# Building the edge-type one-hot on ScalarE over 96 partitions, with its scratch, its semaphores and its consumers

A Trainium2 kernel in raw Bass, reviewed for correctness before it was run.

## The reference

~~~python
import numpy as np
import jax
import jax.numpy as jnp
def _softmax(x, axis=-1):
    return jax.nn.softmax(x, axis=axis)
def _gelu(x):
    return jax.nn.gelu(x, approximate=True)
def _silu(x):
    return jax.nn.silu(x)
def _sigmoid(x):
    return jax.nn.sigmoid(x)
def _layernorm(x, axis=-1, eps=1e-05):
    m = jnp.mean(x, axis=axis, keepdims=True)
    v = jnp.var(x, axis=axis, keepdims=True)
    return (x - m) / jnp.sqrt(v + eps)
def _scatter_add(tgt, idx, src, axis=0):
    return tgt.at[idx].add(src)
def _segment_sum(src, seg, n):
    return jax.ops.segment_sum(src, seg, n)
kernel_name = 'mk_gnn_resnorm_d2_gnn_r8_7613c3'
def setup_inputs(seed: int=0):
    np.random.seed(seed)
    _w = jnp.asarray
    def _rec_inputs():
        import jax
        import jax.numpy as jnp
        _gk = jax.random.key(seed)
        x = -0.0009044 + 1 * jax.random.normal(jax.random.fold_in(_gk, 1), (12500, 32), jnp.float32)
        _s = jax.random.randint(jax.random.fold_in(_gk, 2), (100000,), 0, 12500, jnp.int32)
        _d = jax.random.randint(jax.random.fold_in(_gk, 3), (100000,), 0, 12500, jnp.int32)
        _loop = jnp.arange(12500, dtype=jnp.int32)
        src = jnp.concatenate([_s, _d, _loop])
        dst = jnp.concatenate([_d, _s, _loop])
        _o = jnp.argsort(dst, stable=True)
        src = src[_o]
        dst = dst[_o]
        edge_attr_32 = 0.000196303 + 1.00016 * jax.random.normal(jax.random.fold_in(_gk, 12), (212500, 32), jnp.float32)
        edge_type_86 = jax.random.randint(jax.random.fold_in(_gk, 14), (212500,), 0, 86, jnp.int32)
        return (x, src, dst, edge_attr_32, edge_type_86)
    x, src, dst, edge_attr_32, edge_type_86 = _rec_inputs()
    def _L0_gnn_setup():
        import jax, jax.numpy as jnp
        import numpy as np
        N_NODES = 6250
        N_EDGES = 100000
        X_DIM = 32
        E_DIM = 32
        HID = 64
        OUT = 32
        key = jax.random.key(seed)
        ks = jax.random.split(key, 6)
        x = jax.random.normal(ks[0], (N_NODES, X_DIM), dtype=jnp.float32)
        edge_index = jax.random.randint(ks[1], (2, N_EDGES), 0, N_NODES, dtype=jnp.int64)
        edge_attr = jax.random.normal(ks[2], (N_EDGES, E_DIM), dtype=jnp.float32)
        in_dim = 2 * X_DIM + E_DIM
        W1 = jax.random.normal(ks[3], (in_dim, HID), dtype=jnp.float32) * (1.0 / np.sqrt(in_dim))
        b1 = jnp.zeros((HID,), dtype=jnp.float32)
        W2 = jax.random.normal(ks[4], (HID, OUT), dtype=jnp.float32) * (1.0 / np.sqrt(HID))
        b2 = jnp.zeros((OUT,), dtype=jnp.float32)
        return {'x': x, 'edge_index': edge_index, 'edge_attr': edge_attr, 'W1': W1, 'b1': b1, 'W2': W2, 'b2': b2}
    _L0_gnn_all = _L0_gnn_setup()
    _L0_gnn_in = {k: v for k, v in _L0_gnn_all.items() if k in ('W1', 'b1', 'W2', 'b2')}
    del _L0_gnn_all
    def _L1_gnn_setup():
        import jax, jax.numpy as jnp
        import numpy as np
        N_NODES = 6250
        N_EDGES = 100000
        INP_DIM = 32
        OUT_DIM = 32
        ATTN_DIM = 32
        NUM_RELS = 86
        NUM_BASES = 16
        GAMMA = 0.0
        key = jax.random.key(seed)
        ks = jax.random.split(key, 12)
        return {'h': jax.random.normal(ks[0], (N_NODES, INP_DIM), jnp.float32), 'weight': jax.random.normal(ks[1], (NUM_BASES, INP_DIM, OUT_DIM), jnp.float32), 'w_comp': jax.random.normal(ks[2], (NUM_RELS, NUM_BASES), jnp.float32), 'self_loop_weight': jax.random.normal(ks[3], (INP_DIM, OUT_DIM), jnp.float32), 'A1_w': jax.random.normal(ks[4], (ATTN_DIM, INP_DIM), jnp.float32), 'A1_b': jax.random.normal(ks[5], (ATTN_DIM,), jnp.float32), 'A2_w': jax.random.normal(ks[6], (ATTN_DIM, INP_DIM), jnp.float32), 'A2_b': jax.random.normal(ks[7], (ATTN_DIM,), jnp.float32), 'rel_emb': jax.random.normal(ks[8], (NUM_RELS, ATTN_DIM), jnp.float32), 'src': jax.random.randint(ks[9], (N_EDGES,), 0, N_NODES, jnp.int32), 'dst': jax.random.randint(ks[10], (N_EDGES,), 0, N_NODES, jnp.int32), 'etype': jax.random.randint(ks[11], (N_EDGES,), 0, NUM_RELS, jnp.int32)}
    _L1_gnn_all = _L1_gnn_setup()
    _L1_gnn_in = {k: v for k, v in _L1_gnn_all.items() if k in ('weight', 'w_comp', 'self_loop_weight', 'A1_w', 'A1_b', 'A2_w', 'A2_b', 'rel_emb')}
    del _L1_gnn_all
    return {'x': x, 'src': src, 'dst': dst, 'edge_attr_32': edge_attr_32, 'edge_type_86': edge_type_86, 'L0_gnn_W1': _L0_gnn_in['W1'], 'L0_gnn_b1': _L0_gnn_in['b1'], 'L0_gnn_W2': _L0_gnn_in['W2'], 'L0_gnn_b2': _L0_gnn_in['b2'], 'L1_gnn_weight': _L1_gnn_in['weight'], 'L1_gnn_w_comp': _L1_gnn_in['w_comp'], 'L1_gnn_self_loop_weight': _L1_gnn_in['self_loop_weight'], 'L1_gnn_A1_w': _L1_gnn_in['A1_w'], 'L1_gnn_A1_b': _L1_gnn_in['A1_b'], 'L1_gnn_A2_w': _L1_gnn_in['A2_w'], 'L1_gnn_A2_b': _L1_gnn_in['A2_b'], 'L1_gnn_rel_emb': _L1_gnn_in['rel_emb']}
def reference(x, src, dst, edge_attr_32, edge_type_86, L0_gnn_W1, L0_gnn_b1, L0_gnn_W2, L0_gnn_b2, L1_gnn_weight, L1_gnn_w_comp, L1_gnn_self_loop_weight, L1_gnn_A1_w, L1_gnn_A1_b, L1_gnn_A2_w, L1_gnn_A2_b, L1_gnn_rel_emb):
    import jax
    import jax.numpy as jnp
    def _L0_gnn_ref(x, edge_index, edge_attr, W1, b1, W2, b2):
        import jax, jax.numpy as jnp
        import numpy as np
        N_NODES = 6250
        N_EDGES = 100000
        X_DIM = 32
        E_DIM = 32
        HID = 64
        OUT = 32
        num_nodes = x.shape[0]
        rol, col = (edge_index[0], edge_index[1])
        e_feat = jnp.concatenate([x[rol], x[col], edge_attr], axis=-1)
        h = jax.nn.relu(e_feat @ W1 + b1)
        v = h @ W2 + b2
        x_cand = jax.ops.segment_max(v, col, num_segments=num_nodes)
        return jnp.maximum(x_cand, x[:, -v.shape[-1]:])
    def _L1_gnn_ref(h, weight, w_comp, self_loop_weight, A1_w, A1_b, A2_w, A2_b, rel_emb, src, dst, etype):
        import jax, jax.numpy as jnp
        import numpy as np
        N_NODES = 6250
        N_EDGES = 100000
        INP_DIM = 32
        OUT_DIM = 32
        ATTN_DIM = 32
        NUM_RELS = 86
        NUM_BASES = 16
        GAMMA = 0.0
        E = src.shape[0]
        N = h.shape[0]
        x = h[src]
        y = h[dst]
        c = w_comp[etype]
        xb = jnp.einsum('ei,bio->ebo', x, weight)
        msg = jnp.einsum('eb,ebo->eo', c, xb)
        x_hat = x @ A1_w.T + A1_b
        y_hat = y @ A2_w.T + A2_b + rel_emb[etype]
        scale = jnp.sqrt(jnp.asarray(INP_DIM, h.dtype))
        a = jnp.tanh(jax.nn.relu(jnp.sum(x_hat * y_hat, axis=-1) / scale))
        a = jnp.where(a > GAMMA, a, jnp.zeros_like(a))
        nei = jax.ops.segment_sum(a[:, None] * msg, dst, num_segments=N)
        last_e = jax.ops.segment_max(jnp.arange(E, dtype=jnp.int32), dst, num_segments=N)
        last_e = jnp.clip(last_e, 0, E - 1)
        curr = h[src[last_e]] @ self_loop_weight
        in_deg = jax.ops.segment_sum(jnp.ones((E,), h.dtype), dst, num_segments=N)
        h_new = jnp.where((in_deg > 0)[:, None], nei + curr, jnp.zeros_like(nei))
        return jax.nn.relu(h_new)
    edge_index = jnp.stack([src, dst])
    x = _layernorm(x + _L0_gnn_ref(x, edge_index, edge_attr_32, L0_gnn_W1, L0_gnn_b1, L0_gnn_W2, L0_gnn_b2), axis=-1)
    x = _layernorm(x + _L1_gnn_ref(x, L1_gnn_weight, L1_gnn_w_comp, L1_gnn_self_loop_weight, L1_gnn_A1_w, L1_gnn_A1_b, L1_gnn_A2_w, L1_gnn_A2_b, L1_gnn_rel_emb, src, dst, edge_type_86), axis=-1)
    return x
_drawn_inputs = setup_inputs
def setup_inputs(seed=0):
    import zlib
    import numpy as np
    out = dict(_drawn_inputs(seed))
    spreads = {'L0_gnn_b1': (0.0, 0.1), 'L0_gnn_b2': (0.0, 0.1)}
    factors = {}
    for name, (base, spread) in spreads.items():
        noise = np.random.default_rng([zlib.crc32(name.encode()), seed]).standard_normal(out[name].shape)
        drawn = base * np.exp(spread * noise) if base else spread * noise
        out[name] = jnp.asarray(drawn.astype(out[name].dtype))
    for name, factor in factors.items():
        out[name] = (out[name] * factor).astype(out[name].dtype)
    return out
~~~

## The kernel before

This version passed the check below.

Parts that the change does not touch are left out, as marked.

~~~python
from contextlib import ExitStack
import numpy as np
import concourse.bass as bass
from concourse import mybir
P = 128
N_NODES, N_EDGES = 12500, 212500
F = 32
HID = 64
BASES = 16
STREAMS = 4
LEN = 512
TILES = LEN // P
SLOTS = STREAMS * TILES
STEPS = -(-N_EDGES // (STREAMS * LEN))
STEPS += -STEPS % 8
STREAM = STEPS * LEN
EDGES = STREAMS * STREAM
ROW = EDGES // P
NODE_COLS = -(-N_NODES // P)
NODES = P * NODE_COLS
CHUNK = 14
CHUNKS = NODE_COLS // CHUNK
GROUPS = [(a, min(a + 4, CHUNK)) for a in range(0, CHUNK, 4)]
SHIFT = 16384
SEARCH = 11
SEARCHES = (NODE_COLS + 1) // SEARCH
EARLY_COLS = 5 * SEARCH - 1
COUNTS_ALONE = 8
HALVES = [(0, 1024), (1024, ROW)]
PARTS = 3
KCH = BASES // 4
BIG = 3.0e38
EPS = 1e-5
PRE = 8
AHEAD = 4
HOT = 3
HOTS = (2, 3, 3, 3)
EARLY1 = 2
EARLY_TILES = EARLY1 * SLOTS - 4
FIRST_HOT1 = 6
LAST_HOT1 = STEPS - 2
FEW_HOT = STEPS - 5
PIECES = {1: (2, 4), 2: (5, 8), 3: (7, 12)}
HOTS1 = (1,)
PIECES1 = {1: (0, 0, 6, 11, 11, 16, 21)}
PICK = 14
CLASSES = NODES // (PICK * P)
HOT_COLS = STEPS * HOT
CLASS_COLS = HOT_COLS + EARLY_TILES
C_BANK = [(2, 3, 6)[n % 3] for n in range(SLOTS - 1)] + [3]
C_FREE = [max(m for m in range(-SLOTS, n) if C_BANK[m % SLOTS] == C_BANK[n]) + 1 for n in range(SLOTS)]
G_BUFS = 8
BURST = 4
STEP_WORK = 26
PICK_WORK = PARTS * CLASSES
SLACK0 = 120
SLACK1 = 3
ZERO = 2 * ROW
N_ZERO = EDGES * F // (P * ZERO)
LATE = 2 * STREAMS * LEN + G_BUFS * LEN + 2 * STREAMS * LEN
LATE = max(LATE, ZERO + 3 * ROW + ROW + 1 + (NODE_COLS + 1) * P // 2)
fp32, fp16, bf16, i32 = mybir.dt.float32, mybir.dt.float16, mybir.dt.bfloat16, mybir.dt.int32
ALU = mybir.AluOpType
ACT = mybir.ActivationFunctionType
AX = mybir.AxisListType
def bc(ap, shape, axis):
    return ap.unsqueeze(axis).broadcast_to(shape)
class Step:
    def __init__(self, unroll, i, off):
        self.unroll, self.i, self.off = unroll, i, off
        self.known = isinstance(i, int)
        self.at = i * unroll + off
    def plus(self, n):
        return Step(self.unroll, self.i, self.off + n)
    def slot(self, n):
# ... lines 76 to 111 left out
def build(nc, t):
    ctx = ExitStack()
    with ctx:
        def sb(name, shape, dt=fp32):
            return ctx.enter_context(nc.sbuf_tensor(name, shape, dt))
        def dram(name, shape, dt=fp32):
            return nc.dram_tensor(name, shape, dt, kind="Internal").ap()
        def sem(name):
            return ctx.enter_context(nc.semaphore(name))
        keep_dram = dram("keep_dram", [EDGES], bf16)
        type_dram = dram("type_dram", [EDGES], bf16)
        spread = dram("spread", [EDGES + NODES, F])
        max_rows = dram("max_rows", [EDGES, F])
        sum_rows = dram("sum_rows", [EDGES, 2 * F])
        h_dram = dram("h_dram", [NODES, F])
        xs_dram = [dram(f"xs_dram{u}", [P, LEN]) for u in range(2)]
        y_dram = dram("y_dram", [NODES, F])
        class_dram = dram("class_dram", [STEPS * HOT * P], fp16)
        early_dram = dram("early_dram", [EARLY_TILES * P], fp16)
        onehot_dram = dram("onehot_dram", [STEPS * P, STREAMS * LEN], bf16)
        hot_dram = dram("hot_dram", [STEPS * P, max(HOTS1) * CLASSES * P], bf16)
        ident = sb("ident", [P, P])
        w1 = sb("w1", [P, 3, P])
        w2 = sb("w2", [P, 2, HID])
        b1 = sb("b1", [P, 1])
        b2 = sb("b2", [P, F])
        a1w = sb("a1w", [P, P])
        a1b = sb("a1b", [P, 1])
        a2w = sb("a2w", [P, P])
# ... lines 141 to 147 left out
        rest2 = sb("rest2", [P, F + BASES])
        rel_parts = sb("rel_parts", [P, PARTS, F + BASES], bf16)
        comp_lhs = sb("comp_lhs", [P, 64], bf16)
        row_id = sb("row_id", [P, 1])
        node_half = sb("node_half", [P, NODE_COLS + 1])
        spare_id = sb("spare_id", [P, NODE_COLS])
# ... lines 154 to 162 left out
        type_i = early[:, 2 * ROW:3 * ROW].bitcast(i32)
        keep_b = early[:, 3 * ROW:3 * ROW + ROW // 2].bitcast(bf16)
        type_b = early[:, 3 * ROW + ROW // 2:4 * ROW].bitcast(bf16)
        sel_f = early[:, 4 * ROW:4 * ROW + 2 * KCH * P].rearrange("p (k n) -> p k n", n=P)
        head = sb("head", [P, 1], i32)
# ... lines 168 to 202 left out
        xg1 = rows_in[:, 0:2 * SLOTS * F].rearrange("p (u k f) -> p u k f", u=2, f=F)
        xs = rows_in[:, 2 * SLOTS * F:2 * SLOTS * F + 2 * LEN].rearrange("p (u n) -> p u n", u=2)
        hot1_room = rows_in[:, 2 * SLOTS * F + 2 * LEN:].bitcast(bf16)
        def hot1(s):
            n = hot1_count(s.at)
            start = s.slot(2) * max(HOTS1) * CLASSES * P
            return hot1_room[:, start:start + n * CLASSES * P].rearrange("p (c t n) -> p c t n", c=CLASSES, t=n)
        ea = sb("ea", [P, 2, LEN])
        sp_in = sb("sp_in", [P, 2, SLOTS, F])
        keep = sb("keep", [P, 4, LEN], bf16)
        fresh = sb("fresh", [P, 2, LEN], bf16)
        xt = sb("xt", [P, 2, LEN])
        dt_ = sb("dt_", [P, 2, LEN])
        hid = sb("hid", [P, 2, 2, LEN])
        scan = sb("scan", [P, 2, LEN])
        hot_f, div_f = (hid[:, :, :, :].rearrange("p u q n -> p (u q n)")[:, 2 * CLASS_COLS * k:2 * CLASS_COLS * (k + 1)]
                        for k in range(2))
# ... lines 220 to 223 left out
        out0 = sb("out0", [P, 2, SLOTS, F])
        late = sb("late", [P, LATE])
        at = [0]
        def part(n):
            at[0] += n
            return late[:, at[0] - n:at[0]]
        x4 = part(2 * STREAMS * LEN).rearrange("p (u g n) -> p u g n", u=2, g=STREAMS)
        prod = part(G_BUFS * LEN).rearrange("p (b n) -> p b n", b=G_BUFS)
        types = part(STREAMS * LEN).bitcast(bf16).rearrange("p (u g n) -> p u g n", u=2, g=STREAMS)
        onehot = part(STREAMS * LEN).bitcast(bf16).rearrange("p (u g n) -> p u g n", u=2, g=STREAMS)
        out1_all = early[:, 3 * NODE_COLS * F - 4 * SLOTS * 2 * F:].rearrange("p (u k f) -> p u k f", u=4, k=SLOTS)
        out1 = [out1_all[:, (u + 1) % 4] for u in range(4)]
        at[0] = 0
        zero = part(ZERO)
        lift = part(ROW)
        lift_parts = part(ROW + 1).bitcast(bf16).rearrange("p (c n) -> p c n", c=2)
        below = part((NODE_COLS + 1) * P // 2).bitcast(bf16).rearrange("p (t n) -> p t n", n=P)
        counted = part(ROW).bitcast(bf16).rearrange("p (u n) -> p u n", u=2)
        block_i = part(ROW).bitcast(i32)
        at[0] = 0
# ... lines 244 to 246 left out
        class_hot = [room[:, 0:half_hot].bitcast(bf16).rearrange("p (c t n) -> p c t n", t=HOT, c=CLASSES)
                     for room in (block_i.bitcast(fp32), lift)]
        x_parts = early[:, 0:PARTS * NODE_COLS * F // 2].bitcast(bf16).rearrange(
            "p (c q n) -> p c q n", c=CLASSES, q=PARTS)
        x_rest = node_b[:, :, :].rearrange("p t f -> p (t f)"), node_c[:, :, :].rearrange("p t f -> p (t f)")
        at[0] = 2 * STREAMS * LEN
        h_rest = part(2 * PICK * F).rearrange("p (k n) -> p k n", k=2)
        early_in = part(TILES * P).bitcast(fp16).rearrange("p (u j n) -> p u j n", u=2, j=TILES)
        early_hot = part(CLASSES * P).bitcast(bf16).rearrange("p (u c n) -> p u c n", u=2, c=CLASSES)
        early_picks = part(2 * PICK * F).rearrange("p (u f h) -> p u f h", u=2, h=PICK)
        at[0] = (2 * STREAMS + G_BUFS + 2 * STREAMS) * LEN
        h_low = part(NODE_COLS * F // 2).bitcast(bf16).rearrange("p (c n) -> p c n", c=CLASSES)
        picks1 = part(max(HOTS1) * PICK * F).rearrange("p (t f h) -> p t f h", f=F, h=PICK)
# ... lines 260 to 264 left out
        def lanes_last(tile):
            return tile.rearrange("p (f k) -> p k f", f=F)
        comp = sb("comp", [P, 2, 2, LEN], bf16)
        query, score = (hid[:, 0, k, :] for k in range(2))
        weight = xt
        node_t = hid[:, 1, 1, :]
        psum = ctx.enter_context(nc.psum_tensor("psum", [P, 8, 512], fp32))
# ... lines 272 to 279 left out
        early_bank = [bank[2 + u][:, 0:PICK * F] for u in range(2)]
        loaded = sem("loaded")
        heads_in = sem("heads_in")
        search_in = sem("search_in")
        edges_in = sem("edges_in")
        filled = sem("filled")
        zeroed = sem("zeroed")
        parted = sem("parted")
        prepared = sem("prepared")
        prep_out = sem("prep_out")
        lifted = sem("lifted")
        below_ready = sem("below_ready")
        fetched = [sem(f"fetched{u}") for u in range(2)]
        dve_counted = sem("dve_counted")
        act_counted = sem("act_counted")
        rows_read = sem("rows_read")
        placed = sem("placed")
        x_spread = sem("x_spread")
        ends_in = sem("ends_in")
# ... lines 299 to 310 left out
        y_ready = sem("y_ready")
        picked = sem("picked")
        added = sem("added")
        h_out = sem("h_out")
        y_out = sem("y_out")
        y_spread = sem("y_spread")
        result_out = sem("result_out")
        idx_in = [[sem(f"idx_in{n}_{u}") for u in range((PRE, 2)[n])] for n in range(2)]
        ea_in = [sem(f"ea_in{u}") for u in range(2)]
        types_in = [sem(f"types_in{u}") for u in range(2)]
        spread_in = [[sem(f"spread_in{n}_{u}") for u in range(2)] for n in range(2)]
        keep_in = [[sem(f"keep_in{n}_{u}") for u in range(4)] for n in range(2)]
        gathered = [[sem(f"gathered{n}_{u}") for u in range((PRE, 2)[n])] for n in range(2)]
        stored = [[sem(f"stored{n}_{u}") for u in range((2, 4)[n])] for n in range(2)]
        x_turned = [sem(f"x_turned{n}") for n in range(2)]
        x_ready = [sem(f"x_ready{n}") for n in range(2)]
        s_turned = [sem(f"s_turned{n}") for n in range(2)]
        d_ready = [sem(f"d_ready{n}") for n in range(2)]
        scanned = [sem(f"scanned{n}") for n in range(2)]
# ... lines 330 to 334 left out
        v_done = sem("v_done")
        onehot_ready = sem("onehot_ready")
        onehot_out = [sem(f"onehot_out{u}") for u in range(2)]
        onehot_in = [sem(f"onehot_in{u}") for u in range(2)]
        comp_done = sem("comp_done")
# ... lines 340 to 375 left out
        N_CONST = 16
        N_SEARCH = 8
# ... lines 378 to 407 left out
        spread_heads = spread[0:STREAMS, :]
        max_v = max_rows.rearrange("(s p k) f -> s p k f", s=STEPS, p=P)
        sum_v = sum_rows.rearrange("(s p k) f -> s p k f", s=STEPS, p=P)
        keep_v = keep_dram.rearrange("(g s n) -> s g n", g=STREAMS, s=STEPS)
        type_v = type_dram.rearrange("(g s n) -> s g n", g=STREAMS, s=STEPS)
        ea_v = t["edge_t"].rearrange("p (s n) -> s p n", s=STEPS)
        idx_v = t["src_t"]
        class_v = class_dram.rearrange("(s n) -> s n", s=STEPS)
        hot_v = hot_dram.rearrange("(s p) n -> s p n", p=P)
        onehot_v = onehot_dram.rearrange("(s p) n -> s p n", p=P)
        h_nodes = h_dram.rearrange("(p t) f -> p t f", p=P)
        y_nodes = y_dram.rearrange("(p t) f -> p t f", p=P)
        full = N_NODES // NODE_COLS
        tail = N_NODES - full * NODE_COLS
        out_full = t["out"][0:full * NODE_COLS, :].rearrange("(p t) f -> p t f", p=full)
        out_tail = t["out"][full * NODE_COLS:, :].rearrange("(p t) f -> p t f", p=1)
        def border_rows(eng, table, n):
            ends = table[EDGES - STREAMS:EDGES, 0:F]
            eng.dma_start(border[:, :, :], ends.partition_broadcast(P)).then_inc(border_in[n], 16)
        @block.sync
        def _(sp):
# ... lines 429 to 446 left out
            sp.dma_start(type_i, t["type_rows"]).then_inc(edges_in, 16)
            for tile, name in ((row_id, "row_id"),
                               (ident, "ident"), (w1, "w1"), (w2, "w2"), (b1, "b1"), (a1w, "a1w"),
                               (a1b, "a1b"), (a2w, "a2w"), (self_w, "self_w"), (basis, "basis"),
                               (ones_blk, "ones_blk"), (sel_f, "sel"), (x, "x_nodes")):
                every = tuple(slice(None) for _ in tile.shape)
                sp.dma_start(tile[every], t[name]).then_inc(loaded, 16)
            sp.dma_start(b2[:, :], t["b2"].partition_broadcast(P)).then_inc(loaded, 16)
            sp.dma_start(a2b[:, :], t["a2b"].partition_broadcast(P)).then_inc(loaded, 16)
            sp.dma_start(rel[:, :], t["rel"]).then_inc(loaded, 16)
            sp.wait_ge(filled, 1)
            flat = spread[0:EDGES, :].rearrange("e f -> (e f)").rearrange("(k p n) -> k p n", p=P, n=ZERO)
            for k in range(N_ZERO):
                sp.dma_start(flat[k], zero).then_inc(zeroed, 16)
            sp.wait_ge(prepared, 2)
            sp.dma_start(keep_dram.rearrange("(p n) -> p n", p=P), keep_b).then_inc(prep_out, 16)
            sp.dma_start(type_dram.rearrange("(p n) -> p n", p=P), type_b).then_inc(prep_out, 16)
            sp.wait_ge(prep_out, 32)
            def class_load(s):
                wait_step(sp, s, hot_built, lag=2)
                sp.dma_start(class_in[:, s.slot(2)].rearrange("p t n -> p (t n)"),
                             class_v[s.at].partition_broadcast(P)).then_inc(classes_in[s.slot(2)], 16)
            def hot_save(s):
                wait_step(sp, s, hot_built)
                n = max(HOTS1)
                sp.dma_start(hot_v[s.at][:, 0:n * CLASSES * P].rearrange("p (c t n) -> p c t n", c=CLASSES, t=n),
                             class_hot[s.slot(2)][:, :, HOT - n:HOT, :]).then_inc(hot_saved[s.slot(2)], 16)
            def hot_load(s):
                wait_count(sp, s, hot1_done, hot1_before(s.at - 1))
                sp.dma_start(hot1(s).rearrange("p c t n -> p (c t n)"),
                             hot_v[s.at][:, 0:hot1_count(s.at) * CLASSES * P]).then_inc(hot1_in[s.slot(2)], 16)
            def types_load(s):
                wait_step(sp, s, onehot_ready, lag=2)
                sp.dma_start(types[:, s.slot(2)], type_v[s.at].partition_broadcast(P)).then_inc(types_in[s.slot(2)], 16)
            def onehot_save(s):
                wait_step(sp, s, onehot_ready)
                sp.dma_start(onehot_v[s.at].rearrange("p (g n) -> p g n", g=STREAMS), onehot[:, s.slot(2)]
                             ).then_inc(onehot_out[s.slot(2)], 16)
            def onehot_load(s):
                wait_step(sp, s, comp_done, lag=2)
                wait_step(sp, s, rel_done, lag=2)
                sp.dma_start(onehot[:, s.slot(2)], onehot_v[s.at].rearrange("p (g n) -> p g n", g=STREAMS)
                             ).then_inc(onehot_in[s.slot(2)], 16)
            def keep_load(n, s):
                wait_step(sp, s, scanned[n], lag=4)
                for g in range(STREAMS):
                    sp.dma_start(keep[F * g:F * g + F, s.slot(4), :],
                                 keep_v[s.at][g].partition_broadcast(F)).then_inc(keep_in[n][s.slot(4)], 16)
            sp.wait_ge(zeroed, 16 * N_ZERO)
            sp.wait_ge(class_ready, 1)
            sp.dma_start(class_dram.rearrange("(p n) -> p n", p=P), class_no[:, 0:HOT_COLS]).then_inc(class_out, 16)
# ... lines 498 to 511 left out
            def loads0(s):
                index = s.plus(PRE - 2)
                if index.exists() and (not s.known or index.at >= PRE + AHEAD):
                    index_load0(index)
# ... lines 516 to 519 left out
                keep_load(0, s)
                if hot(s.plus(4)):
                    class_load(s.plus(4))
                if hot(s.plus(2)):
                    hot_save(s.plus(2))
                if s.at >= 1:
                    types_load(s.plus(-1))
                if s.at >= 3:
                    onehot_save(s.plus(-3))
            each_step(loads0, PRE)
            types_load(Step(PRE, 0, STEPS - 1))
# ... lines 531 to 536 left out
            def early_load(q):
                sp.dma_start(early_in[:, q % 2].rearrange("p j n -> p (j n)"), early_v[q].partition_broadcast(P)
                             ).then_inc(early_loaded[q % 2], 16)
            early_load(0)
            early_load(1)
            for n in range(EARLY1):
                sp.wait_ge(onehot_out[n], 16 * (STEPS // 2))
            for n in range(EARLY1):
                onehot_load(Step(4, 0, n))
# ... lines 546 to 568 left out
            def loads1(s):
# ... lines 570 to 576 left out
                if has_pick(s):
                    hot_load(s)
                behind = s.plus(-2)
                if behind.exists():
                    x4_load(behind)
# ... lines 582 to 597 left out
        def _(pool):
# ... lines 599 to 603 left out
            def scatter(table, index, rows_, done):
                calls[0] += 1
                pool.indirect_dma_start(out=table, out_offset=bass.IndirectOffsetOnAxis(ap=index, axis=0),
                                        in_=rows_, in_offset=None).then_inc(done, 16)
            def after_search(call, first_call, first_col):
                col = first_col + (call - first_call) * 9 // 10
# ... lines 610 to 694 left out
        def _(act):
            act.wait_ge(search_in, 16 * N_SEARCH)
            for k in range(1, NODE_COLS + 1, 2):
                for q, (a, b) in enumerate(HALVES):
                    act.wait_ge(fetched[1], 2 * (k // 2) + q + 1)
                    if k > 1:
                        act.wait_ge(act_counted, 2 * (k // 2) + q - 1)
                    act.activation(counted[:, 1, a:b], found[1][:, a:b], ACT.Sign, bias=node_half[:, k:k + 1],
                                   scale=-1.0, accum_out=inside[:, q, k:k + 1]).then_inc(act_counted, 1)
            act.wait_ge(loaded, 16 * N_CONST)
            def store(n, s, tile, view):
                wait_step(act, s, o_ready[n])
                act.dma_start(view[s.at], tile).then_inc(stored[n][s.slot(len(stored[n]))], 16)
            def start_flags(s):
                wait_in(act, s, keep_in[0], 16 * STREAMS)
                wait_step(act, s, scanned[0], lag=2)
                act.activation(fresh[:, s.slot(2), :], keep[:, s.slot(4), :], ACT.Identity, bias=minus_big[:, 0:1],
                               scale=BIG).then_inc(fresh_ready, 1)
            act.wait_ge(filled, 2)
            def step0(s):
                u = s.slot(2)
                start_flags(s)
                wait_step(act, s, x_turned[0])
                wait_step(act, s, hid_done, each=2, lag=2)
                act.copy(xt[:, u, :], bank[0][:, :]).then_inc(x_ready[0], 1)
                for q in range(2):
                    wait_step(act, s, hid_done, each=2, more=q - 1)
                    wait_step(act, s, v_done, lag=2)
                    act.activation(hid[:, u, q, :], bank[2 + q][:, :], ACT.Relu,
                                   bias=b1[:, 0:1]).then_inc(relu_done, 1)
                wait_step(act, s, o_turned[0])
                wait_out(act, s, stored[0])
                act.copy(out0[:, u].rearrange("p k f -> p (k f)"), bank[5][:, :]).then_inc(o_ready[0], 1)
                store(0, s, out0[:, u], max_v)
            each_step(step0, PRE)
            def layer_norm(n):
                act.wait_ge(centred, n + 1)
                act.activation(node_c[:, :, :], node_b[:, :, :], ACT.Square).then_inc(squared, 1)
                act.wait_ge(var_ready, n + 1)
                act.activation(stat_b[:, :], stat_a[:, :], ACT.Sqrt, bias=eps[:, 0:1],
                               scale=1.0 / F).then_inc(dev_ready, 1)
            def turned_copy(n):
                act.wait_ge(turned, n + 1)
                if n > 0:
                    act.wait_ge(mapped, n)
# ... lines 740 to 759 left out
            def attend(s):
                wait_step(act, s, sum_done)
                act.activation(weight[:, s.slot(2), :], bank[1][:, :], ACT.Tanh, scale=float(F) ** -0.5
                               ).then_inc(weight_ready, 1)
            def src_copy(s):
# ... lines 765 to 777 left out
            def step1(s):
                ahead, behind = s.plus(1), s.plus(-1)
                attend(s)
                if ahead.exists():
# ... lines 782 to 801 left out
        def _(dve):
# ... lines 803 to 809 left out
            link(dve.memset(eps[:, :], EPS))
            link(dve.memset(comp_lhs[:, :], 0.0))
            dve.wait_ge(search_in, 16 * N_SEARCH)
            link(dve.tensor_tensor(lift, dst_i, block_i, ALU.subtract))
# ... lines 814 to 817 left out
            link(dve.tensor_copy(head_f[:, :], head[:, :]))
            link(dve.tensor_scalar(head_col[:, :], minus_col[:, :], head_f[:, 0:1], None, ALU.add))
            def count(k):
                for q, (a, b) in enumerate(HALVES):
                    dve.wait_ge(fetched[0], 2 * (k // 2) + q + 1)
                    if k > 0:
                        dve.wait_ge(dve_counted, 2 * (k // 2) + q - 1)
                    dve.tensor_scalar(counted[:, 0, a:b], found[0][:, a:b], node_less[:, k:k + 1], None,
                                      ALU.is_lt, ALU.add, accum_out=inside[:, q, k:k + 1]
                                      ).then_inc(dve_counted, 1)
            def table_row(edge, out, a, b):
                link(dve.tensor_scalar(out, edge, float(STREAMS), None, ALU.mult))
                for g in range(1, STREAMS):
                    link(dve.tensor_scalar(past[:, a:b], edge, float(g * STREAM), float(1 - EDGES), ALU.is_ge,
# ... lines 832 to 879 left out
            def build_hot(s, a=0, b=CLASSES):
                u = s.slot(2)
                if a == 0:
                    wait_count(dve, s, classes_in[u], (s.earlier(2) + 1) * 16)
                    wait_count(dve, s, hot_done, tile_count(s.plus(-1), 0))
                    wait_count(dve, s, hot_saved[u], s.earlier(2) * 16)
                tiles = slice(HOT - max(hot_tiles(s), 1), HOT)
                for c in range(a, b):
                    last_ = dve.tensor_scalar(class_hot[u][:, c, tiles, :], class_in[:, u, tiles, :],
                                              class_id[:, c:c + 1], None, ALU.is_equal)
                if b == CLASSES:
                    last_.then_inc(hot_built, 1)
            def find_lanes(s):
                size = [P, hot_tiles(s), PICK]
                lanes = lane_v[:, s.at, HOT - hot_tiles(s):HOT]
                dve.tensor_tensor(lane_hot[:, 0:hot_tiles(s), :], bc(lane_id[:, :], size, 1), bc(lanes, size, 2),
                                  ALU.is_equal).then_inc(lane_ready, 1)
            def pick_tile(s, t):
                size = [P, F, PICK]
# ... lines 899 to 917 left out
            for c in range(SEARCHES):
# ... lines 919 to 921 left out
                if c == 1:
                    dve.wait_ge(edges_in, 32)
                    dve.tensor_tensor(keep_b, dst_i, prev_i, ALU.is_equal).then_inc(prepared, 1)
                    dve.tensor_copy(type_b, type_i).then_inc(prepared, 1)
                if c == 2:
                    find_classes()
# ... lines 928 to 937 left out
            for n in range(2):
                step = Step(PRE, 0, n)
                find_lanes(step)
                for t in range(hot_tiles(step)):
                    pick_tile(step, t)
                build_hot(step.plus(2))
            dve.wait_ge(placed, 2)
            begin, end = first[:, 0:NODE_COLS], first[:, 1:NODE_COLS + 1]
# ... lines 946 to 949 left out
            for g in range(1, STREAMS):
                link(dve.tensor_scalar(crosses2[:, g, :], begin, float(g * STREAM), None, ALU.is_lt))
                link(dve.tensor_scalar(crosses[:, g, :], last[:, :], float(g * STREAM), None, ALU.is_ge))
                link(dve.tensor_tensor(crosses[:, g, :], crosses[:, g, :], crosses2[:, g, :], ALU.mult))
                link(dve.tensor_scalar(no_cross[:, g, :], crosses[:, g, :], -1.0, BIG, ALU.add, ALU.mult))
            dve.wait_ge(loaded, 16 * N_CONST)
            link(dve.tensor_copy(rel_parts[:, 0, :], rel[:, :]))
            link(dve.tensor_tensor(rest[:, :], rel[:, :], rel_parts[:, 0, :], ALU.subtract))
            link(dve.tensor_copy(rel_parts[:, 1, :], rest[:, :]))
            link(dve.tensor_tensor(rest2[:, :], rest[:, :], rel_parts[:, 1, :], ALU.subtract))
            link(dve.tensor_copy(rel_parts[:, 2, :], rest2[:, :]))
            for q in range(PARTS):
                link(dve.tensor_copy(comp_lhs[:, q * BASES:(q + 1) * BASES], rel_parts[:, q, F:F + BASES]))
            dve.tensor_copy(sel[:, :, :], sel_f[:, :, :]).then_inc(parted, 1)
            for n in range(2, PRE):
# ... lines 965 to 968 left out
                if n + 2 < PRE:
                    build_hot(step.plus(2))
            def before(s, tile, start=0.0):
                u = s.slot(2)
                return start if s.known and s.at == 0 else tile[:, 1 - u, LEN - 1:LEN]
            def spread_scan(n, s, b):
                wait_in(dve, s, keep_in[n], 16 * STREAMS)
                wait_step(dve, s, s_turned[n])
                if n == 0:
                    wait_step(dve, s, d_ready[0], lag=1)
                dve.tensor_tensor_scan(dt_[:, s.slot(2), :], keep[:, s.slot(4), :], bank[b][:, :],
                                       before(s, dt_), ALU.mult, ALU.add).then_inc(d_ready[n], 1)
            def one_hot(s):
                wait_in(dve, s, types_in)
                wait_out(dve, s, onehot_out)
                dve.tensor_scalar(onehot[:, s.slot(2), :, :], types[:, s.slot(2), :, :], row_id[:, 0:1], None,
                                  ALU.is_equal).then_inc(onehot_ready, 1)
            def step0(s):
                u = s.slot(2)
                wait_step(dve, s, hid_done, each=2, lag=2)
                spread_scan(0, s, 1)
                if hot(s.plus(3)):
                    build_hot(s.plus(3))
                n = s.plus(2)
                if pe_picks(n):
                    find_lanes(n)
                    pick_tile(n, 0)
                wait_step(dve, s, v_done)
                wait_step(dve, s, fresh_ready)
                wait_step(dve, s, o_turned[0], lag=2)
                wait_step(dve, s, scanned[0], lag=1)
                dve.tensor_tensor_scan(scan[:, u, :], fresh[:, u, :], bank[4][:, :], before(s, scan, -BIG),
                                       ALU.add, ALU.max).then_inc(scanned[0], 1)
                if pe_picks(n):
                    for t in range(1, hot_tiles(n)):
                        pick_tile(n, t)
                one_hot(s)
            each_step(step0, PRE)
            shape = [P, CHUNK, F]
            def layer_norm(n, out):
                link(dve.tensor_reduce(stat_a[:, :], node_a[:, :, :], AX.X, ALU.add))
                link(dve.tensor_scalar(stat_c[:, :], stat_a[:, :], 1.0 / F, None, ALU.mult))
                dve.tensor_tensor(node_b[:, :, :], node_a[:, :, :], bc(stat_c[:, :], shape, 2), ALU.subtract
                                  ).then_inc(centred, 1)
                dve.wait_ge(centred, n + 1)
                dve.wait_ge(squared, n + 1)
# ... lines 1015 to 1021 left out
            def build_early(n):
# ... lines 1023 to 1026 left out
                for c in range(CLASSES):
                    last_ = dve.tensor_scalar(early_hot[:, u, c, :], early_in[:, q % 2, n % TILES, :],
                                              class_id[:, c:c + 1], None, ALU.is_equal)
                last_.then_inc(early_built, 1)
            build_early(0)
# ... lines 1032 to 1083 left out
            def find_lane(s):
                n = hot1_count(s.at)
                size = [P, n, PICK]
                dve.tensor_tensor(lane_hot[:, 0:n, :], bc(lane_id[:, :], size, 1),
                                  bc(lane_v[:, s.at, HOT - n:HOT], size, 2), ALU.is_equal).then_inc(lane1_ready, 1)
            def mask_hot(s, t):
                size = [P, F, PICK]
# ... lines 1091 to 1101 left out
            def step1(s):
                behind, ahead, later = s.plus(-1), s.plus(1), s.plus(2)
                for t in range(hot1_count(ahead.at)):
                    mask_hot(ahead, t)
# ... lines 1106 to 1167 left out
        def _(pe):
# ... lines 1169 to 1202 left out
            def pick_products(s, a, b):
                for n in range(a, b):
# ... lines 1205 to 1209 left out
                    if c == 0:
                        wait_count(pe, s, hot_read, tile_count(s, t) - 1)
                    for q in range(PARTS):
                        last_ = pe.matmul(hot_bank[tile_slot(s, t)],
                                          class_hot[s.slot(2)][:, c, HOT - hot_tiles(s) + t, :], x_parts[:, c, q, :],
                                          start=c == 0 and q == 0, stop=c == CLASSES - 1 and q == PARTS - 1)
                    if c == CLASSES - 1:
                        last_.then_inc(hot_done, 1)
# ... lines 1218 to 1227 left out
            def step0(s):
# ... lines 1229 to 1231 left out
                spread_turn(0, s, 1)
                n = s.plus(2)
                if pe_picks(n):
                    pieces = PIECES[hot_tiles(n)]
# ... lines 1236 to 1297 left out
            def score_sum(s):
                wait_step(pe, s, score_ready)
                pe.matmul(bank[1][:, :], ones_blk[:, :], score, start=True, stop=True).then_inc(sum_done, 1)
            def compose(s):
                wait_in(pe, s, onehot_in)
                wait_step(pe, s, score_ready, lag=1)
                wait_step(pe, s, weight_ready, lag=1)
                for g in range(STREAMS):
                    o = 64 * (g % 2)
                    last_ = pe.matmul(bank[g // 2][o:o + 64, :], comp_lhs[:, :], onehot[:, s.slot(2), g, :],
                                      start=True, stop=True, tile_position=(0, o))
                last_.then_inc(comp_done, 1)
            def relate(s):
                wait_in(pe, s, onehot_in)
                wait_step(pe, s, query_ready, lag=1)
                if has_pick(s):
                    wait_count(pe, s, hot1_read, hot1_before(s.at + 1))
                for q in range(PARTS):
                    for g in range(STREAMS):
                        last_ = pe.matmul(bank[5][F * g:F * g + F, :], rel_parts[:, q, 0:F],
                                          onehot[:, s.slot(2), g, :], start=q == 0, stop=q == PARTS - 1,
                                          tile_position=(0, F * g))
                last_.then_inc(rel_done, 1)
            def source_turn(s):
                if picked_early(s):
                    pe.wait_ge(early_ready, SLOTS * s.at + early_tiles(s))
                if not picked_early(s) or s.at == 1:
                    wait_count(pe, s, gathered[1][s.slot(2)], gathered1(s, 1))
                if has_pick(s):
                    wait_count(pe, s, hot1_ready, hot1_before(s.at + 1))
# ... lines 1328 to 1336 left out
            def hot_rows(s, piece):
                each = CLASSES * PARTS
                a, b = PIECES1[hot1_count(s.at)][piece:piece + 2]
                for n in range(a, b):
# ... lines 1341 to 1344 left out
                    if rest == 0:
                        wait_step(pe, s, query_ready, lag=1)
                    c, q = divmod(rest, PARTS)
                    last_ = pe.matmul(hot1_bank(s, t), hot1(s)[:, c, t, :], h_parts[q][:, c, :],
                                      start=rest == 0, stop=rest == each - 1)
# ... lines 1350 to 1357 left out
            def step1(s):
                behind, ahead, later = s.plus(-1), s.plus(1), s.plus(2)
                more, pick = ahead.exists(), has_pick(later)
                turns_last = s.known and s.at == STEPS - 2
# ... lines 1362 to 1412 left out
            def pick_early(n):
# ... lines 1414 to 1417 left out
                if n >= 2:
                    pe.wait_ge(early_read, n - 1)
                for k in range(CLASSES * PARTS):
                    c, q = divmod(k, PARTS)
                    last_ = pe.matmul(early_bank[u], early_hot[:, u, c, :], h_parts[q][:, c, :],
# ... lines 1423 to 1451 left out
def kernel(x, src, dst, edge_attr_32, edge_type_86, L0_gnn_W1, L0_gnn_b1, L0_gnn_W2, L0_gnn_b2,
# ... lines 1453 to 1484 left out
    arrays = {
# ... lines 1486 to 1493 left out
        "step_98": np.tile(nodes[:, 0], (P, 1)),
        "minus_col": np.tile(-np.arange(NODE_COLS + 1, dtype=f32), (P, 1)),
# ... lines 1496 to 1500 left out
        "lane_id": np.tile(np.arange(PICK, dtype=f32), (P, 1)),
# ... lines 1502 to 1505 left out
        "b1": np.tile(np.asarray(L0_gnn_b1), 2).reshape(P, 1),
        "b2": np.asarray(L0_gnn_b2),
        "a1w": _blocks(np.asarray(L1_gnn_A1_w).T, 4),
        "a1b": np.tile(np.asarray(L1_gnn_A1_b), 4).reshape(P, 1),
# ... lines 1510 to 1524 left out
    t = {k: nc.dram_tensor("in_" + k, a.shape, mybir.dt.from_np(a.dtype), kind="ExternalInput").ap()
         for k, a in arrays.items()}
    t["out"] = nc.dram_tensor("out", (N_NODES, F), fp32, kind="ExternalOutput").ap()
# ... lines 1528 to 1531 left out
~~~

## The change

The edge-type one-hot of the first pass moves from VectorE to ScalarE: a Square of row minus type, then a Relu of one minus that square, which gives exactly 1 or 0 for integer types. There are only 86 relation types, so the one-hot, its DRAM copy and the two matmuls that use it shrink from 128 to 96 partitions. This takes work off the VectorE queue and cuts DMA traffic. The scratch for the square is laid over the half of the `prod` buffer that the first pass leaves idle, and `prep_out` is folded into `prepared` to keep the number of semaphores unchanged.

~~~diff
--- before.py
+++ after.py
@@ -6,8 +6,9 @@
 N_NODES, N_EDGES = 12500, 212500
 F = 32
 HID = 64
 BASES = 16
+TYPE_ROWS = 96
 STREAMS = 4
 LEN = 512
 TILES = LEN // P
 SLOTS = STREAMS * TILES
@@ -127,9 +128,9 @@
         xs_dram = [dram(f"xs_dram{u}", [P, LEN]) for u in range(2)]
         y_dram = dram("y_dram", [NODES, F])
         class_dram = dram("class_dram", [STEPS * HOT * P], fp16)
         early_dram = dram("early_dram", [EARLY_TILES * P], fp16)
-        onehot_dram = dram("onehot_dram", [STEPS * P, STREAMS * LEN], bf16)
+        onehot_dram = dram("onehot_dram", [STEPS * TYPE_ROWS, STREAMS * LEN], bf16)
         hot_dram = dram("hot_dram", [STEPS * P, max(HOTS1) * CLASSES * P], bf16)
         ident = sb("ident", [P, P])
         w1 = sb("w1", [P, 3, P])
         w2 = sb("w2", [P, 2, HID])
@@ -230,8 +231,9 @@
         x4 = part(2 * STREAMS * LEN).rearrange("p (u g n) -> p u g n", u=2, g=STREAMS)
         prod = part(G_BUFS * LEN).rearrange("p (b n) -> p b n", b=G_BUFS)
         types = part(STREAMS * LEN).bitcast(bf16).rearrange("p (u g n) -> p u g n", u=2, g=STREAMS)
         onehot = part(STREAMS * LEN).bitcast(bf16).rearrange("p (u g n) -> p u g n", u=2, g=STREAMS)
+        gap = late[:, 3 * STREAMS * LEN:4 * STREAMS * LEN].bitcast(bf16).rearrange("p (u g n) -> p u g n", u=2, g=STREAMS)
         out1_all = early[:, 3 * NODE_COLS * F - 4 * SLOTS * 2 * F:].rearrange("p (u k f) -> p u k f", u=4, k=SLOTS)
         out1 = [out1_all[:, (u + 1) % 4] for u in range(4)]
         at[0] = 0
         zero = part(ZERO)
@@ -285,9 +287,8 @@
         filled = sem("filled")
         zeroed = sem("zeroed")
         parted = sem("parted")
         prepared = sem("prepared")
-        prep_out = sem("prep_out")
         lifted = sem("lifted")
         below_ready = sem("below_ready")
         fetched = [sem(f"fetched{u}") for u in range(2)]
         dve_counted = sem("dve_counted")
@@ -316,8 +317,9 @@
         y_spread = sem("y_spread")
         result_out = sem("result_out")
         idx_in = [[sem(f"idx_in{n}_{u}") for u in range((PRE, 2)[n])] for n in range(2)]
         ea_in = [sem(f"ea_in{u}") for u in range(2)]
+        type_gap = sem("type_gap")
         types_in = [sem(f"types_in{u}") for u in range(2)]
         spread_in = [[sem(f"spread_in{n}_{u}") for u in range(2)] for n in range(2)]
         keep_in = [[sem(f"keep_in{n}_{u}") for u in range(4)] for n in range(2)]
         gathered = [[sem(f"gathered{n}_{u}") for u in range((PRE, 2)[n])] for n in range(2)]
@@ -413,9 +415,9 @@
         ea_v = t["edge_t"].rearrange("p (s n) -> s p n", s=STEPS)
         idx_v = t["src_t"]
         class_v = class_dram.rearrange("(s n) -> s n", s=STEPS)
         hot_v = hot_dram.rearrange("(s p) n -> s p n", p=P)
-        onehot_v = onehot_dram.rearrange("(s p) n -> s p n", p=P)
+        onehot_v = onehot_dram.rearrange("(s p) n -> s p n", p=TYPE_ROWS)
         h_nodes = h_dram.rearrange("(p t) f -> p t f", p=P)
         y_nodes = y_dram.rearrange("(p t) f -> p t f", p=P)
         full = N_NODES // NODE_COLS
         tail = N_NODES - full * NODE_COLS
@@ -458,11 +460,11 @@
             flat = spread[0:EDGES, :].rearrange("e f -> (e f)").rearrange("(k p n) -> k p n", p=P, n=ZERO)
             for k in range(N_ZERO):
                 sp.dma_start(flat[k], zero).then_inc(zeroed, 16)
             sp.wait_ge(prepared, 2)
-            sp.dma_start(keep_dram.rearrange("(p n) -> p n", p=P), keep_b).then_inc(prep_out, 16)
-            sp.dma_start(type_dram.rearrange("(p n) -> p n", p=P), type_b).then_inc(prep_out, 16)
-            sp.wait_ge(prep_out, 32)
+            sp.dma_start(keep_dram.rearrange("(p n) -> p n", p=P), keep_b).then_inc(prepared, 16)
+            sp.dma_start(type_dram.rearrange("(p n) -> p n", p=P), type_b).then_inc(prepared, 16)
+            sp.wait_ge(prepared, 2 + 32)
             def class_load(s):
                 wait_step(sp, s, hot_built, lag=2)
                 sp.dma_start(class_in[:, s.slot(2)].rearrange("p t n -> p (t n)"),
                              class_v[s.at].partition_broadcast(P)).then_inc(classes_in[s.slot(2)], 16)
@@ -476,17 +478,17 @@
                 sp.dma_start(hot1(s).rearrange("p c t n -> p (c t n)"),
                              hot_v[s.at][:, 0:hot1_count(s.at) * CLASSES * P]).then_inc(hot1_in[s.slot(2)], 16)
             def types_load(s):
                 wait_step(sp, s, onehot_ready, lag=2)
-                sp.dma_start(types[:, s.slot(2)], type_v[s.at].partition_broadcast(P)).then_inc(types_in[s.slot(2)], 16)
+                sp.dma_start(types[0:TYPE_ROWS, s.slot(2)], type_v[s.at].partition_broadcast(TYPE_ROWS)).then_inc(types_in[s.slot(2)], 16)
             def onehot_save(s):
                 wait_step(sp, s, onehot_ready)
-                sp.dma_start(onehot_v[s.at].rearrange("p (g n) -> p g n", g=STREAMS), onehot[:, s.slot(2)]
+                sp.dma_start(onehot_v[s.at].rearrange("p (g n) -> p g n", g=STREAMS), onehot[0:TYPE_ROWS, s.slot(2)]
                              ).then_inc(onehot_out[s.slot(2)], 16)
             def onehot_load(s):
                 wait_step(sp, s, comp_done, lag=2)
                 wait_step(sp, s, rel_done, lag=2)
-                sp.dma_start(onehot[:, s.slot(2)], onehot_v[s.at].rearrange("p (g n) -> p g n", g=STREAMS)
+                sp.dma_start(onehot[0:TYPE_ROWS, s.slot(2)], onehot_v[s.at].rearrange("p (g n) -> p g n", g=STREAMS)
                              ).then_inc(onehot_in[s.slot(2)], 16)
             def keep_load(n, s):
                 wait_step(sp, s, scanned[n], lag=4)
                 for g in range(STREAMS):
@@ -710,8 +712,17 @@
                 wait_step(act, s, scanned[0], lag=2)
                 act.activation(fresh[:, s.slot(2), :], keep[:, s.slot(4), :], ACT.Identity, bias=minus_big[:, 0:1],
                                scale=BIG).then_inc(fresh_ready, 1)
             act.wait_ge(filled, 2)
+            def one_hot(s):
+                u = s.slot(2)
+                wait_in(act, s, types_in)
+                act.activation(gap[0:TYPE_ROWS, u], types[0:TYPE_ROWS, u], ACT.Square, bias=row_id[0:TYPE_ROWS, 0:1],
+                               scale=-1.0).then_inc(type_gap, 1)
+                wait_step(act, s, type_gap)
+                wait_out(act, s, onehot_out)
+                act.activation(onehot[0:TYPE_ROWS, u], gap[0:TYPE_ROWS, u], ACT.Relu, bias=1.0, scale=-1.0
+                               ).then_inc(onehot_ready, 1)
             def step0(s):
                 u = s.slot(2)
                 start_flags(s)
                 wait_step(act, s, x_turned[0])
@@ -721,13 +732,16 @@
                     wait_step(act, s, hid_done, each=2, more=q - 1)
                     wait_step(act, s, v_done, lag=2)
                     act.activation(hid[:, u, q, :], bank[2 + q][:, :], ACT.Relu,
                                    bias=b1[:, 0:1]).then_inc(relu_done, 1)
+                if s.at >= 1:
+                    one_hot(s.plus(-1))
                 wait_step(act, s, o_turned[0])
                 wait_out(act, s, stored[0])
                 act.copy(out0[:, u].rearrange("p k f -> p (k f)"), bank[5][:, :]).then_inc(o_ready[0], 1)
                 store(0, s, out0[:, u], max_v)
             each_step(step0, PRE)
+            one_hot(Step(PRE, STEPS // PRE - 1, PRE - 1))
             def layer_norm(n):
                 act.wait_ge(centred, n + 1)
                 act.activation(node_c[:, :, :], node_b[:, :, :], ACT.Square).then_inc(squared, 1)
                 act.wait_ge(var_ready, n + 1)
@@ -977,13 +991,8 @@
                 if n == 0:
                     wait_step(dve, s, d_ready[0], lag=1)
                 dve.tensor_tensor_scan(dt_[:, s.slot(2), :], keep[:, s.slot(4), :], bank[b][:, :],
                                        before(s, dt_), ALU.mult, ALU.add).then_inc(d_ready[n], 1)
-            def one_hot(s):
-                wait_in(dve, s, types_in)
-                wait_out(dve, s, onehot_out)
-                dve.tensor_scalar(onehot[:, s.slot(2), :, :], types[:, s.slot(2), :, :], row_id[:, 0:1], None,
-                                  ALU.is_equal).then_inc(onehot_ready, 1)
             def step0(s):
                 u = s.slot(2)
                 wait_step(dve, s, hid_done, each=2, lag=2)
                 spread_scan(0, s, 1)
@@ -1001,9 +1010,8 @@
                                        ALU.add, ALU.max).then_inc(scanned[0], 1)
                 if pe_picks(n):
                     for t in range(1, hot_tiles(n)):
                         pick_tile(n, t)
-                one_hot(s)
             each_step(step0, PRE)
             shape = [P, CHUNK, F]
             def layer_norm(n, out):
                 link(dve.tensor_reduce(stat_a[:, :], node_a[:, :, :], AX.X, ALU.add))
@@ -1303,9 +1311,9 @@
                 wait_step(pe, s, score_ready, lag=1)
                 wait_step(pe, s, weight_ready, lag=1)
                 for g in range(STREAMS):
                     o = 64 * (g % 2)
-                    last_ = pe.matmul(bank[g // 2][o:o + 64, :], comp_lhs[:, :], onehot[:, s.slot(2), g, :],
+                    last_ = pe.matmul(bank[g // 2][o:o + 64, :], comp_lhs[0:TYPE_ROWS, :], onehot[0:TYPE_ROWS, s.slot(2), g, :],
                                       start=True, stop=True, tile_position=(0, o))
                 last_.then_inc(comp_done, 1)
             def relate(s):
                 wait_in(pe, s, onehot_in)
@@ -1313,10 +1321,10 @@
                 if has_pick(s):
                     wait_count(pe, s, hot1_read, hot1_before(s.at + 1))
                 for q in range(PARTS):
                     for g in range(STREAMS):
-                        last_ = pe.matmul(bank[5][F * g:F * g + F, :], rel_parts[:, q, 0:F],
-                                          onehot[:, s.slot(2), g, :], start=q == 0, stop=q == PARTS - 1,
+                        last_ = pe.matmul(bank[5][F * g:F * g + F, :], rel_parts[0:TYPE_ROWS, q, 0:F],
+                                          onehot[0:TYPE_ROWS, s.slot(2), g, :], start=q == 0, stop=q == PARTS - 1,
                                           tile_position=(0, F * g))
                 last_.then_inc(rel_done, 1)
             def source_turn(s):
                 if picked_early(s):
~~~

## The check

The check is the build for the chip, then a run in the instruction-level simulator with its race detector on. The run must end, and the outputs must be finite and agree with the reference within bounds. The ways it can end:

A. it passes
B. a data race: two accesses to the same memory (SBUF, PSUM or DRAM) that nothing orders, a PSUM bank conflict among them
C. a semaphore race: a wait that different increments can meet, or an increment or clear that is not ordered with a wait and can change what the wait sees
D. deadlock or hang: instructions wait on each other for ever, whether the build finds the cycle, the simulator stops, or the run times out
E. NaN or inf turns up in an output or on the way
F. wrong values: finite, but they differ from the reference by more than the check allows
G. a read of memory that was never written or still holds another tile's data, or an access out of bounds
H. the build refuses the kernel: no space, an operand or instruction that the hardware rules do not allow, or a check of the builder such as low-precision accumulation
I. the chip stops the program with an error

## The review, before the run

**Scratch `gap` (the place that deserves the least trust).** `gap` is words 6144..8192 of `late`.
- In the search phase, `lift_parts` takes 4992..6657 and `below` 6657..12993, so `gap` lies over both. PE reads them until the last fetch.
- The first `gap` write is `one_hot(0)` in ACT's step 1, after `wait_in(act, s, types_in)`. SP issues that load only after `hot_save(2)` waited on `hot_built`. VectorE signals that after its search loop, whose counts waited on `fetched`. The search reads are therefore finished.
- The visible first-pass users of `late` stay clear: `class_hot` is at 3328..4672 and 14657..16001, `types` and `onehot` at 8192..12288. The hidden parts restart at 0 and should end below `lift`.
- After the pass, `early_hot` (5504..6400) and `early_picks` (6400..7296) overlap `gap`. VectorE fills them after `early_loaded`. SP calls `early_load` after the last one-hot saves, which wait for `onehot_ready` = 104. The last Relu is therefore done.

**Reuse of `gap`, `types` and `onehot`.**
- Read after write on one engine: `wait_step(act, s, type_gap)` stands between Square and Relu.
- `gap[u]` and `types[u]` at step s: `types_load` waits `onehot_ready` with lag 2, so Relu(s-2) is complete before the load that Square(s) waits for.
- `onehot[u]`: `wait_out(act, s, onehot_out)` holds Relu(s) until save(s-2) has landed. `onehot_save` waits `onehot_ready`.

**Counts.** STEPS is 104. ACT runs `one_hot` for 0..102 inside steps 1..103 and once more for 103, since `Step(8, 12, 7)` has `at` = 103 and slot 1. That gives 104 increments of both `type_gap` and `onehot_ready`. SP makes 104 type loads and 104 one-hot saves, 52 of each per slot; the final wait `16 * (STEPS // 2)` on `onehot_out` requires the saves.

**Deadlock.** ACT step s needs `types_in(s-1)` and the save of s-3, both from SP `loads0(s)`. In the visible code, `loads0(s)` needs `scanned(s-4)`, `hot_built(s+2)` from VectorE step s-1, and `onehot_ready(s-3)` from ACT step s-2. Nothing there needs step s. Before, VectorE step s waited for `loads0(s+1)`, so the new demand is no tighter. At the tail, `types_load(103)` needs Relu(101), which runs in ACT step 102.

**Lost VectorE ordering.** SP formerly learned from `onehot_ready` that VectorE's pass was over. The last `one_hot` now follows ACT's wait on `o_turned[0]` of step 103, which follows `scanned`. The early loads of the second pass keep the same guarantee.

**`prepared`.** The two VectorE increments reach 2. SP issues its DMAs only after `wait_ge(prepared, 2)`, so they cannot satisfy that wait early, and 34 needs every increment. The Trainium skill's "DMA: Bandwidth & Descriptors" page advises a dedicated semaphore that is zero at first DMA use and waits at multiples of 16. This departs from that advice, but the arithmetic is unambiguous. A hidden use of the removed `prep_out` would break the build; none is visible.

**Shapes and operands.**
- `onehot_dram` is 104*96 rows and `onehot_v` splits by 96. All three DMAs use `0:TYPE_ROWS`.
- Both matmuls slice both operands to 96 rows starting at partition 0, so rows 96..127 are never read. The row position stays 0 and the output slices are unchanged. A 96-row contraction with an explicit `tile_position` is new here and should fit the full-height tile.
- `bias=1.0` is a literal where other nonzero biases are tiles, a small builder risk.
- `row_id` is among the 16 loads that ACT waits for in `loaded`.

**Numerics.** Types and rows are small integers, exact in bf16. The square is 0 on a match. Otherwise it is at least 1, and bf16 rounding of larger squares keeps them above 1. Relu(1 - gap) is exactly 1 or 0. Types stop at 85, so 96 rows cover them all, and a padding type past the rows gives a zero column.

Chances: A 81%, B 6%, C 3%, D 3%, E 1%, F 2%, G 1%, H 3%, I 0%.

Forecast: A

## The result

The version passed the check. It also gave the right result on a Trainium2 chip.

## Why

The simulator run, with its race detector on, ended with values within bounds, and the chip gave the right result. No run with a part left out is shown, so every slip below is reasoned from the code and not run.

**Scratch `gap`.** It is words 6144..8192 of `late`, the upper half of `prod`, and ends exactly where `types` starts. Its size fits: 2 slots of 4 x 512 bf16 values are 2048 words.
- Earlier tenants there are the end of `lift_parts` (to 6657) and the start of `below` (from 6657). The first Square stands behind `wait_in(act, s, types_in)`. SP issues that load in `loads0(1)`, after `hot_save(2)` waited on `hot_built`. VectorE builds that block after its search loop, whose counts wait on `fetched`.
- Later tenants, besides `prod` itself, whose uses lie in lines left out, are `early_hot` (5504..6400) and `early_picks` (6400..7296). `loads0` saves steps 0 to 100 only, while `sp.wait_ge(onehot_out[n], 16 * (STEPS // 2))` needs 52 saves per slot. Between the early loads and that wait no save is printed, so the last three come before `early_load(0)`. Each waits for `onehot_ready`, so the last Relu has finished reading `gap`. VectorE's own wait for the early load lies in lines left out.

The lower half of `prod` (4096..6144) would have met the `class_hot` block at 3328..4672, which the first pass uses at the same time; 2048 words higher, the scratch would have met `types`.

**The two ScalarE instructions.** `wait_step(act, s, type_gap)` stands between Square and Relu, so the write is complete before the read. Without it, only program order would join them. For slot reuse, `types_load` waits on `onehot_ready` with lag 2, and `wait_out(act, s, onehot_out)` holds the Relu until the save two steps back has landed.

**Counts.** `one_hot(s.plus(-1))` covers steps 0 to 102, and `one_hot(Step(PRE, STEPS // PRE - 1, PRE - 1))` covers 12 * 8 + 7 = 103. Without that last call, `onehot_ready` would stop at 103, the save of step 103 would never issue, and SP would wait for ever.

**Progress.** ACT step s needs the type load of s-1 and the save of s-3, both in `loads0(s)`. Visible waits there reach back to Relu(s-3) in ACT step s-2 and to VectorE step s-1. None needs ACT step s. Calling `one_hot(s)` in step s instead would have needed `loads0(s+1)`, whose `hot_save` needs VectorE step s. VectorE builds that block before its `v_done` wait, so even that form is not shown to hang.

**`prepared`.** SP issues its two DMAs only after `sp.wait_ge(prepared, 2)`. Only then can their 32 increments arrive, and `2 + 32` needs all of them. A wait of 32 could have passed with two DMA increments missing.

**Rows and values.** Types stop at 85, so 96 rows cover them. Save, load and both matmuls are cut to `0:TYPE_ROWS`, and both matmul operands alike, so rows 96..127 of `onehot`, which this pass no longer writes, are read by none of the printed instructions. A match gives a square of 0 and a result of 1. Any other pair gives a square of at least 1, and bf16 rounding does not bring it below 1, so Relu gives 0. Fewer than 86 rows would have dropped relation types.

The run also settles that `bias=1.0` and a 96-row matmul with an explicit `tile_position` build. It does not show which wait carries each ordering. Lines left out may hold further ones, such as those around the other users of `prod`.

## On a chip

A simulator pass leaves open whether the ScalarE tables give exactly 0 for a matching type and never less than 1 after rounding otherwise; the chip run gave the right result, so any such error did not spoil the output for these inputs, though the run does not show the one-hot itself to be exact. The skill page "ScalarE: Activation LUTs" says functions are evaluated from tables with an error budget, 1 ULP for square and relu. That the bf16 store of the square would absorb such an error at 1 is reasoned from the code.

## The review in hindsight

The forecast was right. The deciding step was the treatment of `gap`: the review worked out its word range, listed earlier and later tenants of `late`, though not the second pass's use of `prod` itself, and tied each one listed to a wait. The count of 104 trips, with the extra call after the loop, and the order of the `prepared` increments closed the next two risks.

"SP calls `early_load` after the last one-hot saves" was stated without its reason. It can be derived from printed code: `loads0` saves only up to step 100, the wait on `onehot_out` needs 52 per slot, and nothing printed between the early loads and that wait saves anything.

The doubt over `bias=1.0` as "a small builder risk" was fairly weighed, and the build accepted it. No real flaw was found.

## What to carry to other kernels

When work moves to another engine and takes a scratch laid over idle memory, work out the scratch's range in words. Then list the tenants before and after it, and find the wait that separates each. When the moved work lags by one step, count its increments over the whole loop, including the call after it, against the final waits.

If a DMA issued by SP, as here, joins a semaphore that compute instructions already raise, check that the DMA is issued only after the compute count was met and that the next wait needs every increment; the skill page "DMA: Bandwidth & Descriptors" asks for a dedicated semaphore that is 0 at its first DMA use and is waited on at multiples of 16, which this kernel departs from. When an operand loses rows, cut every reader to the rows that are still written, and both matmul operands alike.
